# A change to a kernel

A Trainium2 kernel in raw Bass. Each change is traced through the code before it is run; then its result is given, and at the end why.

## The inputs

The reference program's inputs, by name, type and shape:

~~~text
x: float32 [8, 128, 512]
itok_B_0_23: int32 [8]
L0_cond_W: float32 [512, 512]
L0_cond_b: float32 [512]
L0_cond_lora_As: float32 [32, 512, 16]
L0_cond_lora_Bs: float32 [32, 16, 512]
L0_ffn_base_w: float32 [512, 512]
L0_ffn_base_b: float32 [512]
L0_ffn_A: float32 [64, 512]
L0_ffn_B: float32 [16, 512, 64]
L0_ffn_router_w: float32 [16, 512]
~~~

## The kernel

This version passes the check below. Parts that the changes do not touch are left out, as marked.

~~~python
from contextlib import ExitStack
import concourse.bass as bass
from concourse import mybir
F32 = mybir.dt.float32
F32R = mybir.dt.float32r
I32 = mybir.dt.int32
ALU = mybir.AluOpType
ACT = mybir.ActivationFunctionType
AX_X = mybir.AxisListType.X
P = 128
NT = 8
D = 512
KC = D // P
R = 16
RH = 64
E = 16
SMALL = RH + E
W2N = D + SMALL
MVN = R + W2N
MVA = MVN + R
W2H = W2N // 2
MVH = MVN // 2
BANK = 512
GN = E * RH
GC = GN // P
GH = GC // 2
SLOTS = 32
AL = 2 * KC * R
# ... lines 29 to 41 stand in the diff
            return ctx.enter_context(nc.sbuf_tensor(name, shape, dt))
        def bank(name, shape=(P, D)):
            return ctx.enter_context(nc.psum_tensor(name, list(shape), F32))
        def sem(name):
            return ctx.enter_context(nc.semaphore(name))
        xt_raw = sb("xt_raw", [P, NT, KC * P])
        xn = sb("xn", [P, NT, D])
        w_raw_all = sb("w_raw_all", [P, KC * (D + W2N)])
        w_raw = w_raw_all[:, :].rearrange("p (k n) -> p k n", k=KC)
        lora_raw = sb("lora_raw", [P, NT, AL])
        exp_raw_all = sb("exp_raw_all", [P, GC * D])
        exp_raw = exp_raw_all[:, :].rearrange("p (c n) -> p c n", c=GC)
        slot_row = sb("slot_row", [1, NT], I32)
        b1_col = sb("b1_col", [P, KC])
        b2_row = sb("b2_row", [1, D])
        w_hi_all = sb("w_hi_all", [P, KC * (D + W2N)], F32R)
        w_lo_all = sb("w_lo_all", [P, KC * (D + W2N)], F32R)
        w_hi = w_hi_all[:, :].rearrange("p (k n) -> p k n", k=KC)
        w_lo = w_lo_all[:, :].rearrange("p (k n) -> p k n", k=KC)
        lb_hi = sb("lb_hi", [P, KC, NT * R], F32R)
        lb_lo = sb("lb_lo", [P, KC, NT * R], F32R)
        p_hi = sb("p_hi", [P, KC, MVA], F32R)
        p_lo = sb("p_lo", [P, KC, MVA], F32R)
        c_hi = sb("c_hi", [P, W2N], F32R)
        c_lo = sb("c_lo", [P, W2N], F32R)
        bias_part = sb("bias_part", [P, W2N])
        bp_hi = sb("bp_hi", [P, W2N], F32R)
# ... lines 69 to 75 stand in the diff
        x_lo = sb("x_lo", [P, 2, KC, P], F32R)
        ident = sb("ident", [P, P])
# ... lines 78 to 110 stand in the diff
        a_cols = (slice(0, R), slice(MVN, MVA))
        z_lora = (BANK - MVH, BANK + MVH - R)
        z_small = (BANK - MVH + R, BANK - MVH)
        z_base = (z_small[0] + SMALL, z_small[1] + SMALL)
        first_half = ((slice(BANK - MVH, BANK), slice(0, MVH)),
                      (slice(BANK, BANK + MVH), slice(R + MVH, MVA)))
        other_half = ((slice(BANK, BANK + MVH), slice(MVH, MVN)),
                      (slice(BANK - MVH, BANK), slice(R, R + MVH)))
        in_w = [sem(f"in_w{k}") for k in range(KC)]
        in_w2_left = sem("in_w2_left")
        in_w_left = sem("in_w_left")
        in_w2_right = sem("in_w2_right")
        in_slots = sem("in_slots")
        in_lora = sem("in_lora")
        in_b = sem("in_b")
        in_xt = [sem("in_xt_first"), sem("in_xt_next"), sem("in_xt_rest")]
        in_exp = [sem(f"in_exp{q}") for q in range(4)]
        in_xn = [sem("in_xn_first"), sem("in_xn_rest")]
# ... lines 129 to 136 stand in the diff
        wh_done = sem("wh_done")
        wl_first = sem("wl_first")
        wl_done = sem("wl_done")
        lbh_done = sem("lbh_done")
        lbl_done = sem("lbl_done")
        pe_p = sem("pe_p")
        ph_done = sem("ph_done")
        pl_done = sem("pl_done")
        pe_c = sem("pe_c")
        ch_done = sem("ch_done")
        cl_done = sem("cl_done")
        bias_step = sem("bias_step")
        bph_done = sem("bph_done")
        bpl_done = sem("bpl_done")
        pe_bias = sem("pe_bias")
        bh_done = sem("bh_done")
        bl_done = sem("bl_done")
        eh_done = sem("eh_done")
        el_pool_done = sem("el_pool_done")
        el_done = sem("el_done")
# ... lines 157 to 163 stand in the diff
        pe_first = sem("pe_first")
        pe_x = sem("pe_x")
        hh_done = sem("hh_done")
        hl_done = sem("hl_done")
        pe_ht = sem("pe_ht")
        ht_done = sem("ht_done")
        pe_z = sem("pe_z")
        small_done = sem("small_done")
# ... lines 172 to 178 stand in the diff
        den_done = sem("den_done")
# ... lines 180 to 185 stand in the diff
        gh_done = sem("gh_done")
        gl_done = sem("gl_done")
        pe_d = sem("pe_d")
        out_done = sem("out_done")
        block = ctx.enter_context(nc.Block())
        @block.sync
        def _(sp):
            def load_w(k):
                sp.dma_start(w_raw[:, k, :], w_cat[k]).then_inc(in_w[k], 16)
            for cols, landed in ((W2_LEFT, in_w2_left), (W_LEFT, in_w_left), (W2_RIGHT, in_w2_right),
# ... lines 196 to 257 stand in the diff
                sp.wait_ge(out_done, NT + half)
                sp.dma_start(out[NT - 1, :, cols], xn[:, NT - 1, cols]).then_inc(stored, 16)
            sp.wait_ge(stored, 16 * (NT + 1))
        @block.gpsimd
        def _(pool):
            pool.memset(ident[:, :], 0.0).then_inc(consts, 1)
            pool.wait_ge(consts, 1)
            pool.affine_select(out=ident[:, :], in_=ident[:, :], compare_op=ALU.not_equal, fill=1.0,
# ... lines 266 to 277 stand in the diff
                pool.tensor_tensor(x_lo[:, par].rearrange("p k n -> p (k n)"), xt_raw[:, t, :],
                                   x_hi[:, par].rearrange("p k n -> p (k n)").bitcast(F32),
                                   ALU.subtract).then_inc(x_done, 1)
            def lora_a_parts(t):
                cols = a_cols[t % 2]
                la = lora_raw[:, t, 0:KC * R].rearrange("p (k r) -> p k r", k=KC)
                pool.wait_ge(in_lora, 16 * NT)
                if t >= 2:
                    pool.wait_ge(pe_first, t - 1)
                pool.tensor_copy(p_hi[:, :, cols], la).then_inc(lah_done, 1)
                pool.wait_ge(lah_done, t + 1)
                pool.tensor_tensor(p_lo[:, :, cols], la, p_hi[:, :, cols].bitcast(F32),
                                   ALU.subtract).then_inc(x_done, 1)
            def split_experts_lo(q):
                js = slice(q * GC // 4, (q + 1) * GC // 4)
                pool.wait_ge(eh_done, q + 1)
                pool.tensor_tensor(e_lo[:, js, :], exp_raw[:, js, :], e_hi[:, js, :].bitcast(F32),
                                   ALU.subtract).then_inc(el_pool_done, 1)
            x_lo_part(0)
# ... lines 297 to 307 stand in the diff
        def _(act):
            act.wait_ge(in_w_left, 16)
# ... lines 310 to 315 stand in the diff
            def x_hi_part(t):
                par = t % 2
                if t >= 2:
                    act.wait_ge(pe_x, t - 1)
                nc.scalar.activation(x_hi[:, par].rearrange("p k n -> p (k n)"), xt_raw[:, t, :],
                                     ACT.Copy).then_inc(xh_done, 1)
            def split_experts(q):
                js = slice(q * GC // 4, (q + 1) * GC // 4)
                act.wait_ge(in_exp[q], 16)
                nc.scalar.activation(e_hi[:, js, :], exp_raw[:, js, :], ACT.Copy).then_inc(eh_done, 1)
            def folded_hi(n):
                act.wait_ge(pe_p, n + 1)
                nc.scalar.activation(p_hi[:, FOLDS[n], R:MVN], w2_cols(pairs[FOLDS[n]]),
                                     ACT.Copy).then_inc(ph_done, 1)
            def load_experts(q):
                js = slice(q * GC // 4, (q + 1) * GC // 4)
                act.dma_start(exp_raw[:, js, :], experts[:, js, :]).then_inc(in_exp[q], 16)
            act.wait_ge(in_xt[0], 16)
# ... lines 334 to 376 stand in the diff
                if t >= 1:
# ... lines 378 to 392 stand in the diff
                if t >= 2:
# ... lines 394 to 422 stand in the diff
                    x_hi_part(t + 5)
                g_hi(t + 1, 0)
# ... lines 425 to 432 stand in the diff
                    lora_hi(t + 5)
        @block.vector
        def _(dve):
            nc.vector.memset(zeros.bitcast(F32), 0.0).then_inc(warm, 1)
            dve.wait_ge(in_w2_left, 16)
            nc.vector.tensor_copy(w_hi[:, 0, W2_LEFT], w_raw[:, 0, W2_LEFT]).then_inc(wh_first, 1)
            dve.wait_ge(in_w2_right, 16)
            nc.vector.tensor_copy(w_hi[:, 0, W2_RIGHT], w_raw[:, 0, W2_RIGHT]).then_inc(wh_first, 1)
            dve.wait_ge(wh_first, 2)
            nc.vector.tensor_tensor(w_lo[:, 0, D:], w_raw[:, 0, D:], w_hi[:, 0, D:].bitcast(F32),
                                    ALU.subtract).then_inc(wl_first, 1)
            dve.wait_ge(wh_left, 1)
            dve.wait_ge(wh_done, 1)
            nc.vector.tensor_tensor(w_lo[:, 0, 0:D], w_raw[:, 0, 0:D], w_hi[:, 0, 0:D].bitcast(F32),
                                    ALU.subtract).then_inc(wl_done, 1)
            for k in range(1, KC):
                dve.wait_ge(wh_done, k + 1)
                nc.vector.tensor_tensor(w_lo[:, k, :], w_raw[:, k, :], w_hi[:, k, :].bitcast(F32),
                                        ALU.subtract).then_inc(wl_done, 1)
            dve.wait_ge(in_b, 32)
            nc.vector.tensor_scalar(bias_part[:, :], w_raw[:, 0, D:], b1_col[:, 0:1], None,
                                    ALU.mult).then_inc(bias_step, 1)
            for k in range(1, KC):
                dve.wait_ge(bias_step, k)
                nc.vector.scalar_tensor_tensor(out=bias_part[:, :], in0=w_raw[:, k, D:],
                                               scalar=b1_col[:, k:k + 1], in1=bias_part[:, :],
                                               op0=ALU.mult, op1=ALU.add).then_inc(bias_step, 1)
            dve.wait_ge(bias_step, KC)
            nc.vector.tensor_tensor(bias_part[0:1, SMALL:], bias_part[0:1, SMALL:], b2_row[0:1, :],
                                    ALU.add).then_inc(bias_step, 1)
            def folded_lo(n):
                dve.wait_ge(ph_done, n + 1)
                m = FOLDS[n]
                nc.vector.tensor_tensor(p_lo[:, m, R:MVN], w2_cols(pairs[m]),
                                        p_hi[:, m, R:MVN].bitcast(F32), ALU.subtract).then_inc(pl_done, 1)
            def split_experts_lo(q):
                js = slice(q * GC // 4, (q + 1) * GC // 4)
# ... lines 470 to 499 stand in the diff
                dve.wait_ge(pe_z, t + 1)
                if t >= 2:
                    dve.wait_ge(pe_rt, t - 1)
                if t >= 1:
                    dve.wait_ge(exp_done, t)
                nc.vector.tensor_copy(routed[:, par, :],
                                      ps_z[par][:, z_small[par]:z_base[par]]).then_inc(small_done, 1)
                dve.wait_ge(small_done, t + 1)
                nc.vector.tensor_reduce(neg_max[:, :], routed[:, par, RH:SMALL], AX_X, ALU.max,
                                        negate=True).then_inc(max_done, 1)
                dve.wait_ge(in_xn[0 if t < 2 else 1], 16)
# ... lines 511 to 550 stand in the diff
                dve.wait_ge(gh_done, 2 * t + half + 1)
                nc.vector.tensor_tensor(gt_lo[:, t % 2, js, :], g[:, js, :],
                                        gt_hi[:, t % 2, js, :].bitcast(F32),
                                        ALU.subtract).then_inc(gl_done, 1)
            def finish(t):
# ... lines 556 to 579 stand in the diff
                    finish(t - 1)
                weigh(t + 1, 0)
                weigh(t + 1, 1)
                g_lo(t + 1, 0)
                g_lo(t + 1, 1)
                if t + 4 < NT:
                    read_z(t + 4)
                    route(t + 4)
                if t + 5 < NT:
                    lora_lo(t + 5)
            finish(NT - 2)
            for half in range(2):
                cols = slice(half * D // 2, (half + 1) * D // 2)
# ... lines 593 to 597 left out
        def _(pe):
            def mm(out_ap, lhs, rhs, first, last):
                return nc.tensor.matmul(out_ap, lhs, rhs, start=first, stop=last)
            def halves(pair, lo_col, border, lhs, rhs, first, last):
                mm(pair[:, lo_col:BANK], lhs, rhs[:, 0:border], first, last)
                n = rhs.shape[-1] - border
                return mm(pair[:, BANK:BANK + n], lhs, rhs[:, border:], first, last)
# ... lines 605 to 608 left out
            def fold_pass(m, k, lhs, rhs, first, last):
                return halves(pairs[m], BANK - W2H, W2H, lhs[:, k, m * P:(m + 1) * P],
                              rhs[:, k, D:], first, last)
            def fold_first(m, out_cols, cols):
                mm(pairs[m][:, out_cols], w_hi[:, 0, m * P:(m + 1) * P], w_hi[:, 0, cols], True, False)
            pe.wait_ge(wh_first, 1)
            pe.wait_ge(wh_left, 1)
            fold_first(0, slice(BANK - W2H, BANK), W2_LEFT)
            fold_first(1, slice(BANK - W2H, BANK), W2_LEFT)
            pe.wait_ge(wh_first, 2)
            fold_first(0, slice(BANK, BANK + W2H), W2_RIGHT)
            fold_first(1, slice(BANK, BANK + W2H), W2_RIGHT)
# ... lines 621 to 634 left out
                for m in range(KC):
                    fold_pass(m, k, w_hi, w_lo, False, False)
                    fold_pass(m, k, w_lo, w_hi, False, False)
            def fold_last(m):
                fold_pass(m, KC - 1, w_hi, w_hi, False, False)
                fold_pass(m, KC - 1, w_hi, w_lo, False, False)
                fold_pass(m, KC - 1, w_lo, w_hi, False, True).then_inc(pe_p, 1)
            pe.wait_ge(wh_done, KC)
# ... lines 643 to 668 stand in the diff
                out_cols, cols = other_half[t % 2]
                x_side(t, out_cols, cols).then_inc(pe_x, 1)
            def x_side(t, out_cols, cols):
                par = t % 2
                for k in range(KC):
                    if t == 0 and k == 0:
                        pe.wait_ge(pl_done, KC)
                    for n, (lhs, rhs) in enumerate(((x_hi, p_hi), (x_hi, p_lo), (x_lo, p_hi))):
                        last = mm(ps_z[par][:, out_cols], lhs[:, par, k, :], rhs[:, k, cols],
                                  k == 0 and n == 0, k == KC - 1 and n == 2)
                return last
            def lora_transpose(t):
                pe.wait_ge(hh_done, t + 1)
                pe.wait_ge(hl_done, t + 1)
                if t == 0:
# ... lines 684 to 694 stand in the diff
                nc.tensor.matmul(ps_z[par][:, z_small[par]:BANK], ht[:, par, :], c_stack[:, t, 0:border],
                                 start=False, stop=True, skip_group_check=True)
                nc.tensor.matmul(ps_z[par][:, BANK:BANK + W2N - border], ht[:, par, :], c_stack[:, t, border:],
                                 start=False, stop=True, skip_group_check=True).then_inc(pe_z, 1)
            def routing_transpose(t):
# ... lines 700 to 705 stand in the diff
                for c in chunks:
                    if c in (0, GH):
                        pe.wait_ge(gh_done, 2 * t + (1 if c == 0 else 2))
                        pe.wait_ge(gl_done, 2 * t + (1 if c == 0 else 2))
                    for n, (lhs, rhs) in enumerate(((gt_hi, e_hi), (gt_hi, e_lo), (gt_lo, e_hi))):
                        last = mm(out_ap, lhs[:, par, c, :], rhs[:, c, cols],
                                  c == 0 and n == 0, c == GC - 1 and n == 2)
                if chunks[-1] == GC - 1:
                    last.then_inc(pe_d, 1)
            def iteration(t):
                def experts_part(*chunks):
                    experts_product(t, chunks, ps_d[t % 2], slice(0, D))
                if t + 4 < NT:
                    x_other(t + 4)
                if t >= 2:
                    pe.wait_ge(out_done, t - 1)
                experts_part(0)
# ... lines 723 to 730 stand in the diff
                experts_part(6)
                if t + 5 < NT:
                    x_first(t + 5)
                experts_part(7)
            x_first(0)
            x_other(0)
            lora_transpose(0)
            x_first(1)
# ... lines 739 to 742 left out
            lora_product(1)
            routing_transpose(0)
            x_other(2)
            lora_transpose(2)
            x_first(3)
            lora_product(2)
            routing_transpose(1)
            x_other(3)
# ... lines 751 to 760 stand in the diff
            pe.wait_ge(out_done, NT - 2)
            for half in range(2):
                experts_product(NT - 1, range(GC), ps_last[half], slice(half * D // 2, (half + 1) * D // 2))
def kernel(x, itok_B_0_23, L0_cond_W, L0_cond_b, L0_cond_lora_As, L0_cond_lora_Bs, L0_ffn_base_w,
           L0_ffn_base_b, L0_ffn_A, L0_ffn_B, L0_ffn_router_w):
    import numpy as np
    import concourse.bacc as bacc
# ... lines 768 to 774 left out
    w_cat = c(np.concatenate([np.asarray(L0_cond_W), w2], axis=1).reshape(KC, P, D + W2N))
    a = np.asarray(L0_cond_lora_As).reshape(SLOTS, KC, P, R).transpose(0, 2, 1, 3).reshape(SLOTS, P, KC * R)
    b = np.asarray(L0_cond_lora_Bs).reshape(SLOTS, R, KC, P).transpose(0, 3, 2, 1).reshape(SLOTS, P, KC * R)
    tables = c(np.concatenate([a, b], axis=2))
    ex = np.asarray(L0_ffn_B).transpose(0, 2, 1).reshape(GC, P, D)
    arrays = {
        "x_t": x_t, "x_n": x_n, "w_cat": w_cat, "tables": tables,
        "slots": c(np.asarray(itok_B_0_23).reshape(1, NT)),
        "b1": c(np.asarray(L0_cond_b).reshape(KC, P).T), "b2": c(np.asarray(L0_ffn_base_b).reshape(1, D)),
# ... lines 784 to 786 left out
    aps = [nc.dram_tensor(n, v.shape, mybir.dt.from_np(v.dtype), kind="ExternalInput").ap()
           for n, v in arrays.items()]
    out = nc.dram_tensor("out", (NT, P, D), F32, kind="ExternalOutput").ap()
# ... lines 790 to 792 left out
~~~

## The check

Each version is built for the chip and then run in the instruction-level simulator with its race detector on. The run must end, and the outputs must be finite and agree with the reference within bounds. A version can fail by a data race, a semaphore race, a deadlock, NaN or inf, wrong values, a read of memory that it has not written, or a refusal by the build. The simulator fills memory that was never written with NaN and refuses most reads of bytes that still belong to an earlier tile.

## Change 1, to the kernel above

~~~diff
--- before.py
+++ after.py
@@ -29,13 +29,14 @@
 LORA_SCALE = 2.0
 DELTA_SCALE = 0.5
 TOPW_EPS = 1e-6
-HR = 3 * R
-HB = HR + 2
-HT = 66
+HR = 4 * R
+HT = HR + 2
+NB = 3
 FOLDS = (2, 1, 0, 3)
 W_LEFT, W_RIGHT = slice(0, D // 2), slice(D // 2, D)
 W2_LEFT, W2_RIGHT = slice(D, D + W2H), slice(D + W2H, D + W2N)
 WARM_UP = 13
+ACT_TABLES = 2
 def adaln_ffn_kernel(nc, x_t, x_n, w_cat, tables, slots, b1, b2, experts, out):
     with ExitStack() as ctx:
         def sb(name, shape, dt=F32):
@@ -69,7 +70,7 @@
         bp_lo = sb("bp_lo", [P, W2N], F32R)
         bias_hi = sb("bias_hi", [1, W2N], F32R)
         bias_lo = sb("bias_lo", [1, W2N], F32R)
-        c_stack = sb("c_stack", [P, NT, W2N], F32R)
+        c_stack = sb("c_stack", [HT, NT, W2N], F32R)
         e_hi = sb("e_hi", [P, GC, D], F32R)
         e_lo = sb("e_lo", [P, GC, D], F32R)
         x_hi = sb("x_hi", [P, 2, KC, P], F32R)
@@ -78,33 +79,34 @@
         ones = sb("ones", [P, P], F32R)
         zeros = e_hi[:, 0, 0:2 * P]
         h_stack = sb("h_stack", [P, HT])
-        ht = sb("ht", [P, 2, P], F32R)
+        ht = sb("ht", [HT, 2, P], F32R)
         routed = sb("routed", [P, 2, SMALL])
         neg_max = sb("neg_max", [P, 1])
         probs = sb("probs", [P, E + 8])
         prob_sum = sb("prob_sum", [P, 1])
         top8 = sb("top8", [P, 8])
-        chosen = sb("chosen", [P, 8])
-        rest = sb("rest", [P, E + 8])
         picked = sb("picked", [P, E])
         den0 = sb("den0", [P, 1])
         den = sb("den", [P, 1])
         rden = sb("rden", [P, 1])
-        weight_rows = w_raw_all[:, 0:2 * GC * P].rearrange("p (a j n) -> p a j n", a=2, j=GC)
-        hidden = w_raw_all[:, 2 * GC * P:2 * GC * P + 2 * P].rearrange("p (a n) -> p a n", a=2)
+        weight_rows = w_raw_all[:, 0:NB * GC * P].rearrange("p (a j n) -> p a j n", a=NB, j=GC)
+        hidden = w_raw_all[:, NB * GC * P:NB * (GC + 1) * P].rearrange("p (a n) -> p a n", a=NB)
+        weight_cols = w_raw_all[RH:SMALL, NB * (GC + 1) * P:NB * (GC + 2) * P].rearrange(
+            "p (a n) -> p a n", a=NB)
         g = exp_raw_all[:, 0:GC * P].rearrange("p (j n) -> p j n", j=GC)
         gt_hi = w_hi_all[:, 0:2 * GC * P].rearrange("p (a j n) -> p a j n", a=2, j=GC)
         gt_lo = w_lo_all[:, 0:2 * GC * P].rearrange("p (a j n) -> p a j n", a=2, j=GC)
-        spill = nc.dram_tensor("spill", (NT, SMALL, P), F32, kind="Internal").ap()
+        spill = nc.dram_tensor("spill", (NT, 2, GC, P), F32, kind="Internal").ap()
         c_spill = nc.dram_tensor("c_spill", (2, NT, R, W2N), F32, kind="Internal").ap()
         pairs = [bank(f"pair{n}", (P, 2 * BANK)) for n in range(4)]
-        ps_c = pairs[2]
-        ps_b = pairs[1]
+        ps_c = pairs[1]
+        ps_b = pairs[2]
         ps_z = pairs[0:2]
         ps_d = [pairs[2][:, 0:BANK], pairs[2][:, BANK:]]
         ps_warm = pairs[3][:, BANK:BANK + 2 * P]
         ps_ht = pairs[3][0:HT, 0:P]
-        ps_rt = pairs[3][0:SMALL, BANK:BANK + P]
+        ps_rt = pairs[3][0:SMALL, P:2 * P]
+        rest = pairs[3][:, BANK:BANK + E + 8]
         ps_last = [ps_d[1][:, 0:D // 2], pairs[0][:, 0:D // 2]]
         def w2_cols(ps):
             return ps[:, BANK - W2H:BANK + W2H]
@@ -129,8 +131,9 @@
         stacked = [sem("stacked_first"), sem("stacked_second"), sem("stacked_rest")]
         stacked_bias = sem("stacked_bias")
         c_spilled = sem("c_spilled")
-        spilled = sem("spilled")
-        spread = [sem("spread_even"), sem("spread_odd")]
+        spilled = [sem(f"spilled{n}") for n in range(NB)]
+        doubled = [sem(f"doubled{n}") for n in range(NB)]
+        spread = [sem(f"spread{n}") for n in range(NB)]
         stored = sem("stored")
         wh_first = sem("wh_first")
         wh_left = sem("wh_left")
@@ -157,7 +160,6 @@
         warm = sem("warm")
         pe_warm = sem("pe_warm")
         consts = sem("consts")
-        stack_zeroed = sem("stack_zeroed")
         xh_done = sem("xh_done")
         lah_done = sem("lah_done")
         x_done = sem("x_done")
@@ -172,7 +174,7 @@
         max_done = sem("max_done")
         exp_done = sem("exp_done")
         top_done = sem("top_done")
-        chosen_done = sem("chosen_done")
+        top_cut = sem("top_cut")
         rest_done = sem("rest_done")
         picked_done = sem("picked_done")
         den0_done = sem("den0_done")
@@ -180,6 +182,7 @@
         rden_done = sem("rden_done")
         weights_done = sem("weights_done")
         pe_rt = sem("pe_rt")
+        wc_done = sem("wc_done")
         rt_done = sem("rt_done")
         acc_done = sem("acc_done")
         g_done = sem("g_done")
@@ -196,62 +199,52 @@
                                  (W_RIGHT, in_w[0])):
                 sp.dma_start(w_raw[:, 0, cols], w_cat[0, :, cols]).then_inc(landed, 16)
             sp.dma_start(slot_row[:, :], slots).then_inc(in_slots, 16)
-            load_w(1)
-            sp.dma_start(b1_col[:, :], b1).then_inc(in_b, 16)
-            load_w(2)
-            sp.dma_start(b2_row[:, :], b2).then_inc(in_b, 16)
-            load_w(3)
+            for k in range(1, KC):
+                load_w(k)
             sp.dma_start(xt_raw[:, 0:2, :], x_t[:, 0:2, :]).then_inc(in_xt[0], 16)
             sp.wait_ge(in_slots, 16)
-            for t in range(NT):
+            for t in range(NT - ACT_TABLES):
                 slot = sp.value_load(slot_row[0:1, t:t + 1], min_val=0, max_val=SLOTS - 1)
                 src = tables[bass.ds(slot, 1), :, :].rearrange("o p n -> p (o n)")
                 sp.dma_start(lora_raw[:, t, :], src).then_inc(in_lora, 16)
-            def stack(t):
-                for n, part in ((0, c_hi), (2, c_hi), (1, c_lo)):
-                    if n == 1:
-                        sp.wait_ge(cl_done, 1)
-                    sp.dma_start(c_stack[n * R:(n + 1) * R, t, :].bitcast(F32),
-                                 part[t * R:(t + 1) * R, :].bitcast(F32)).then_inc(stacked[t], 16)
-            sp.wait_ge(stack_zeroed, 1)
-            sp.wait_ge(ch_done, 1)
-            stack(0)
-            sp.wait_ge(bh_done, 1)
-            sp.wait_ge(bl_done, 1)
-            for n, part in ((0, bias_hi), (1, bias_lo)):
+                if t == 0:
+                    sp.dma_start(b1_col[:, :], b1).then_inc(in_b, 16)
+                    sp.dma_start(b2_row[:, :], b2).then_inc(in_b, 16)
+            for n, (part, done) in enumerate(((bias_hi, bh_done), (bias_lo, bl_done))):
+                sp.wait_ge(done, 1)
                 sp.dma_start(c_stack[HR + n:HR + n + 1, :, :].bitcast(F32),
                              part[0:1, :].unsqueeze(1).to_broadcast([1, NT, W2N]).bitcast(F32)
                              ).then_inc(stacked_bias, 16)
-            stack(1)
-            for n, part in ((0, c_hi), (1, c_lo)):
-                sp.dma_start(c_spill[n].rearrange("t r n -> (t r) n"),
-                             part[:, :].bitcast(F32)).then_inc(c_spilled, 16)
+            for part, done, rows in ((c_hi, ch_done, 0), (c_lo, cl_done, 2)):
+                sp.wait_ge(done, 1)
+                for n in range(rows, rows + 2):
+                    sp.dma_start(c_stack[n * R:(n + 1) * R, 0, :].bitcast(F32),
+                                 part[0:R, :].bitcast(F32)).then_inc(stacked[0], 16)
             sp.wait_ge(c_spilled, 32)
-            for n, part in ((0, 0), (1, 1), (2, 0)):
-                sp.dma_start(c_stack[n * R:(n + 1) * R, 2:NT, :].bitcast(F32),
-                             c_spill[part, 2:NT].rearrange("t r n -> r t n")).then_inc(stacked[2], 16)
+            for ts, landed in ((slice(1, 2), stacked[1]), (slice(2, NT), stacked[2])):
+                for n in range(4):
+                    sp.dma_start(c_stack[n * R:(n + 1) * R, ts, :].bitcast(F32),
+                                 c_spill[n // 2, ts].rearrange("t r n -> r t n")).then_inc(landed, 16)
             def spread_routing(t):
-                par = t % 2
+                b = t % NB
                 sp.wait_ge(rt_done, t + 1)
-                sp.dma_start(spill[t], hidden[0:SMALL, par, :]).then_inc(spilled, 16)
-                sp.wait_ge(spilled, 16 * (t + 1))
-                if t >= 2:
-                    sp.wait_ge(g_done, 2 * (t - 2) + 2)
-                weights = spill[t, RH:SMALL, :].rearrange("(j a) n -> a j n", a=2)
+                sp.dma_start(hidden[RH:P, b, :], hidden[0:RH, b, :]).then_inc(doubled[b], 16)
+                sp.wait_ge(spilled[b], 16 * (t // NB + 1))
+                if t >= NB:
+                    sp.wait_ge(g_done, 2 * (t - NB) + 2)
                 for a in range(2):
-                    sp.dma_start(weight_rows[a * RH:(a + 1) * RH, par, :, :],
-                                 weights[a].partition_broadcast(RH)).then_inc(spread[par], 16)
-                sp.dma_start(hidden[RH:P, par, :], spill[t, 0:RH, :]).then_inc(spread[par], 16)
+                    sp.dma_start(weight_rows[a * RH:(a + 1) * RH, b, :, :],
+                                 spill[t, a].partition_broadcast(RH)).then_inc(spread[b], 16)
             def store(t):
                 sp.wait_ge(out_done, t + 1)
                 sp.dma_start(out[t], xn[:, t, :]).then_inc(stored, 16)
-            spread_routing(0)
-            spread_routing(1)
+            for t in range(NB):
+                spread_routing(t)
             for t in range(NT - 1):
                 if t >= 1:
                     store(t - 1)
-                if t + 2 < NT:
-                    spread_routing(t + 2)
+                if t + NB < NT:
+                    spread_routing(t + NB)
             store(NT - 2)
             for half in range(2):
                 cols = slice(half * D // 2, (half + 1) * D // 2)
@@ -266,12 +259,7 @@
                                base=0, pattern=[[-1, P]], channel_multiplier=1).then_inc(consts, 1)
             pool.memset(ones[:, :].bitcast(F32), 1.0).then_inc(consts, 1)
             pool.memset(probs[:, E:E + 8], -1.0).then_inc(consts, 1)
-            pool.memset(chosen[:, 2:8], -1.0).then_inc(consts, 1)
-            pool.memset(h_stack[:, HR:HB], 1.0).then_inc(consts, 1)
-            pool.memset(h_stack[:, HB:HT], 0.0).then_inc(consts, 1)
-            pool.memset(ht[:, :, :].rearrange("p a n -> p (a n)").bitcast(F32), 0.0).then_inc(consts, 1)
-            pool.memset(c_stack[:, :, :].rearrange("p t n -> p (t n)").bitcast(F32),
-                        0.0).then_inc(stack_zeroed, 1)
+            pool.memset(h_stack[:, HR:HT], 1.0).then_inc(consts, 1)
             def x_lo_part(t):
                 par = t % 2
                 pool.wait_ge(xh_done, t + 1)
@@ -297,11 +285,13 @@
             lora_a_parts(0)
             lora_a_parts(1)
             x_lo_part(1)
-            split_experts_lo(0)
             x_lo_part(2)
             lora_a_parts(2)
-            split_experts_lo(1)
-            for t in range(3, NT):
+            split_experts_lo(2)
+            x_lo_part(3)
+            lora_a_parts(3)
+            split_experts_lo(3)
+            for t in range(4, NT):
                 x_lo_part(t)
                 lora_a_parts(t)
         @block.scalar
@@ -310,6 +300,11 @@
             nc.scalar.activation(w_hi[:, 0, W_LEFT], w_raw[:, 0, W_LEFT], ACT.Copy).then_inc(wh_left, 1)
             act.wait_ge(in_w[0], 16)
             nc.scalar.activation(w_hi[:, 0, W_RIGHT], w_raw[:, 0, W_RIGHT], ACT.Copy).then_inc(wh_done, 1)
+            act.wait_ge(in_slots, 16)
+            for t in range(NT - ACT_TABLES, NT):
+                slot = act.value_load(slot_row[0:1, t:t + 1], min_val=0, max_val=SLOTS - 1)
+                src = tables[bass.ds(slot, 1), :, :].rearrange("o p n -> p (o n)")
+                act.dma_start(lora_raw[:, t, :], src).then_inc(in_lora, 16)
             for k in range(1, KC):
                 act.wait_ge(in_w[k], 16)
                 nc.scalar.activation(w_hi[:, k, :], w_raw[:, k, :], ACT.Copy).then_inc(wh_done, 1)
@@ -334,43 +329,48 @@
             x_hi_part(0)
             x_hi_part(1)
             load_experts(0)
+            load_experts(1)
             act.dma_start(xt_raw[:, 2:4, :], x_t[:, 2:4, :]).then_inc(in_xt[1], 16)
+            load_experts(2)
             act.dma_start(xn[:, 0:2, :], x_n[:, 0:2, :]).then_inc(in_xn[0], 16)
-            for q in range(1, 4):
-                load_experts(q)
+            load_experts(3)
             act.dma_start(xt_raw[:, 4:NT, :], x_t[:, 4:NT, :]).then_inc(in_xt[2], 16)
             act.dma_start(xn[:, 2:NT, :], x_n[:, 2:NT, :]).then_inc(in_xn[1], 16)
+            act.wait_ge(bias_step, KC + 1)
+            nc.scalar.activation(bp_hi[:, :], bias_part[:, :], ACT.Copy).then_inc(bph_done, 1)
             folded_hi(0)
             act.wait_ge(in_lora, 16 * NT)
             nc.scalar.activation(lb_hi[:, :, :].rearrange("p k (t r) -> p t k r", t=NT),
                                  lora_raw[:, :, KC * R:AL].rearrange("p t (k r) -> p t k r", k=KC),
                                  ACT.Copy).then_inc(lbh_done, 1)
-            folded_hi(1)
-            act.wait_ge(bias_step, KC + 1)
-            nc.scalar.activation(bp_hi[:, :], bias_part[:, :], ACT.Copy).then_inc(bph_done, 1)
-            folded_hi(2)
-            folded_hi(3)
+            for n in range(1, KC):
+                folded_hi(n)
+            act.wait_ge(pe_bias, 1)
+            nc.scalar.activation(bias_hi[:, :], w2_cols(ps_b)[0:1, :], ACT.Copy).then_inc(bh_done, 1)
             act.wait_ge(pe_warm, 1)
             split_experts(0)
+            split_experts(1)
             act.wait_ge(pe_c, 1)
             nc.scalar.activation(c_hi[:, :], w2_cols(ps_c), ACT.Copy).then_inc(ch_done, 1)
-            act.wait_ge(pe_bias, 1)
-            nc.scalar.activation(bias_hi[:, :], w2_cols(ps_b)[0:1, :], ACT.Copy).then_inc(bh_done, 1)
+            for n, (part, done) in enumerate(((c_hi, ch_done), (c_lo, cl_done))):
+                act.wait_ge(done, 1)
+                act.dma_start(c_spill[n].rearrange("t r n -> (t r) n"),
+                              part[:, :].bitcast(F32)).then_inc(c_spilled, 16)
+            h_parts = h_stack[:, 0:HR].rearrange("p (a b r) -> p a b r", a=2, b=2)
             def lora_hi(t):
                 z = z_lora[t % 2]
                 act.wait_ge(pe_first, t + 1)
                 if t >= 1:
                     act.wait_ge(pe_ht, t)
                 src = ps_z[t % 2][:, z:z + R].unsqueeze(1).to_broadcast([P, 2, R])
-                dst = h_stack[:, 0:2 * R].rearrange("p (a r) -> p a r", a=2).bitcast(F32R)
-                nc.scalar.activation(dst, src, ACT.Copy, scale=LORA_SCALE).then_inc(hh_done, 1)
+                nc.scalar.activation(h_parts[:, :, 0, :].bitcast(F32R), src, ACT.Copy, scale=LORA_SCALE).then_inc(hh_done, 1)
             def lora_t(t):
                 act.wait_ge(pe_ht, t + 1)
                 if t >= 2:
                     act.wait_ge(pe_z, t - 1)
                 else:
-                    act.wait_ge(consts, 8)
-                nc.scalar.activation(ht[0:HT, t % 2, :], ps_ht, ACT.Copy).then_inc(ht_done, 1)
+                    act.wait_ge(consts, 5)
+                nc.scalar.activation(ht[:, t % 2, :], ps_ht, ACT.Copy).then_inc(ht_done, 1)
             def exps(t):
                 act.wait_ge(small_done, t + 1)
                 act.wait_ge(max_done, t + 1)
@@ -378,15 +378,20 @@
                     act.wait_ge(picked_done, t)
                     act.wait_ge(den0_done, t)
                 else:
-                    act.wait_ge(consts, 8)
+                    act.wait_ge(consts, 5)
                 nc.scalar.activation(probs[:, 0:E], routed[:, t % 2, RH:SMALL], ACT.Exp,
                                      bias=neg_max[:, 0:1],
                                      accum_out=prob_sum[:, 0:1]).then_inc(exp_done, 1)
             def routing_rows(t):
+                b = t % NB
                 act.wait_ge(pe_rt, t + 1)
-                if t >= 2:
-                    act.wait_ge(g_done, 2 * (t - 2) + 2)
-                nc.scalar.activation(hidden[0:SMALL, t % 2, :], ps_rt, ACT.Copy).then_inc(rt_done, 1)
+                if t >= NB:
+                    act.wait_ge(spilled[b], 16 * (t // NB))
+                    act.wait_ge(g_done, 2 * (t - NB) + 2)
+                nc.scalar.activation(weight_cols[:, b, :], ps_rt[RH:SMALL, :], ACT.Copy).then_inc(wc_done, 1)
+                nc.scalar.activation(hidden[0:RH, b, :], ps_rt[0:RH, :], ACT.Copy).then_inc(rt_done, 1)
+                act.wait_ge(wc_done, t + 1)
+                act.dma_start(spill[t].rearrange("a j n -> (a j) n"), weight_cols[:, b, :]).then_inc(spilled[b], 16)
             def g_hi(t, half):
                 js = slice(half * GH, (half + 1) * GH)
                 act.wait_ge(g_done, 2 * t + half + 1)
@@ -394,29 +399,29 @@
                     act.wait_ge(pe_d, t - 1)
                 nc.scalar.activation(gt_hi[:, t % 2, js, :], g[:, js, :], ACT.Copy).then_inc(gh_done, 1)
             lora_hi(0)
-            split_experts(1)
+            split_experts(2)
             act.wait_ge(in_xt[1], 16)
             lora_t(0)
             x_hi_part(2)
             lora_hi(1)
             exps(0)
             lora_t(1)
-            split_experts(2)
+            split_experts(3)
             x_hi_part(3)
             lora_hi(2)
             routing_rows(0)
             exps(1)
+            act.wait_ge(in_xt[2], 16)
             lora_t(2)
-            split_experts(3)
-            act.wait_ge(in_xt[2], 16)
             x_hi_part(4)
             lora_hi(3)
             routing_rows(1)
             exps(2)
             lora_t(3)
+            lora_hi(4)
             g_hi(0, 0)
             g_hi(0, 1)
-            lora_hi(4)
+            routing_rows(2)
             exps(3)
             for t in range(NT - 1):
                 if t + 5 < NT:
@@ -425,8 +430,8 @@
                 g_hi(t + 1, 1)
                 if t + 4 < NT:
                     lora_t(t + 4)
-                if t + 2 < NT:
-                    routing_rows(t + 2)
+                if t + NB < NT:
+                    routing_rows(t + NB)
                 if t + 4 < NT:
                     exps(t + 4)
                 if t + 5 < NT:
@@ -470,30 +475,31 @@
                 dve.wait_ge(eh_done, q + 1)
                 nc.vector.tensor_tensor(e_lo[:, js, :], exp_raw[:, js, :], e_hi[:, js, :].bitcast(F32),
                                         ALU.subtract).then_inc(el_done, 1)
+            dve.wait_ge(bph_done, 1)
+            nc.vector.tensor_tensor(bp_lo[:, :], bias_part[:, :], bp_hi[:, :].bitcast(F32),
+                                    ALU.subtract).then_inc(bpl_done, 1)
             folded_lo(0)
             dve.wait_ge(lbh_done, 1)
             nc.vector.tensor_tensor(lb_lo[:, :, :].rearrange("p k (t r) -> p t k r", t=NT),
                                     lora_raw[:, :, KC * R:AL].rearrange("p t (k r) -> p t k r", k=KC),
                                     lb_hi[:, :, :].rearrange("p k (t r) -> p t k r", t=NT).bitcast(F32),
                                     ALU.subtract).then_inc(lbl_done, 1)
-            folded_lo(1)
-            folded_lo(2)
-            dve.wait_ge(bph_done, 1)
-            nc.vector.tensor_tensor(bp_lo[:, :], bias_part[:, :], bp_hi[:, :].bitcast(F32),
-                                    ALU.subtract).then_inc(bpl_done, 1)
-            folded_lo(3)
+            for n in range(1, KC):
+                folded_lo(n)
+            dve.wait_ge(bh_done, 1)
+            nc.vector.tensor_tensor(bias_lo[:, :], w2_cols(ps_b)[0:1, :], bias_hi[:, :].bitcast(F32),
+                                    ALU.subtract).then_inc(bl_done, 1)
             dve.wait_ge(ch_done, 1)
             nc.vector.tensor_tensor(c_lo[:, :], w2_cols(ps_c), c_hi[:, :].bitcast(F32),
                                     ALU.subtract).then_inc(cl_done, 1)
-            dve.wait_ge(bh_done, 1)
-            nc.vector.tensor_tensor(bias_lo[:, :], w2_cols(ps_b)[0:1, :], bias_hi[:, :].bitcast(F32),
-                                    ALU.subtract).then_inc(bl_done, 1)
+            h_parts = h_stack[:, 0:HR].rearrange("p (a b r) -> p a b r", a=2, b=2)
             def lora_lo(t):
                 z = z_lora[t % 2]
                 dve.wait_ge(hh_done, t + 1)
                 nc.vector.scalar_tensor_tensor(
-                    out=h_stack[:, 2 * R:3 * R].bitcast(F32R), in0=ps_z[t % 2][:, z:z + R],
-                    scalar=LORA_SCALE, in1=h_stack[:, 0:R],
+                    out=h_parts[:, :, 1, :].bitcast(F32R),
+                    in0=ps_z[t % 2][:, z:z + R].unsqueeze(1).to_broadcast([P, 2, R]),
+                    scalar=LORA_SCALE, in1=h_parts[:, :, 0, :],
                     op0=ALU.mult, op1=ALU.subtract).then_inc(hl_done, 1)
             def read_z(t):
                 par = t % 2
@@ -511,40 +517,42 @@
                 nc.vector.tensor_tensor(xn[:, t, :], ps_z[par][:, z_base[par]:z_base[par] + D], xn[:, t, :],
                                         ALU.add).then_inc(acc_done, 1)
             def route(t):
-                dve.wait_ge(consts, 8)
+                dve.wait_ge(consts, 5)
                 dve.wait_ge(exp_done, t + 1)
                 nc.vector.max(top8[:, :], probs[:, :]).then_inc(top_done, 1)
                 dve.wait_ge(top_done, t + 1)
-                nc.vector.tensor_copy(chosen[:, 0:2], top8[:, 0:2]).then_inc(chosen_done, 1)
+                nc.vector.memset(top8[:, 2:8], -1.0).then_inc(top_cut, 1)
                 nc.vector.tensor_scalar(den0[:, :], prob_sum[:, :], TOPW_EPS, top8[:, 0:1],
                                         ALU.mult, ALU.add).then_inc(den0_done, 1)
-                dve.wait_ge(chosen_done, t + 1)
-                nc.vector.match_replace(rest[:, :], chosen[:, :], probs[:, :], 0.0).then_inc(rest_done, 1)
+                dve.wait_ge(top_cut, t + 1)
+                nc.vector.match_replace(rest, top8[:, :], probs[:, :], 0.0).then_inc(rest_done, 1)
                 dve.wait_ge(den0_done, t + 1)
-                nc.vector.tensor_scalar(den[:, :], den0[:, :], top8[:, 1:2], 1.0 / DELTA_SCALE,
+                nc.vector.tensor_scalar(den[:, :], den0[:, :], top8[:, 1:2], -1.0 / DELTA_SCALE,
                                         ALU.add, ALU.mult).then_inc(den_done, 1)
                 dve.wait_ge(rest_done, t + 1)
-                nc.vector.tensor_tensor(picked[:, :], probs[:, 0:E], rest[:, 0:E],
+                nc.vector.tensor_tensor(picked[:, :], rest[:, 0:E], probs[:, 0:E],
                                         ALU.subtract).then_inc(picked_done, 1)
                 dve.wait_ge(den_done, t + 1)
                 nc.vector.reciprocal(rden[:, :], den[:, :]).then_inc(rden_done, 1)
                 dve.wait_ge(picked_done, t + 1)
                 dve.wait_ge(rden_done, t + 1)
-                nc.vector.tensor_scalar(routed[:, t % 2, RH:SMALL], picked[:, :], rden[:, 0:1], None,
-                                        ALU.mult).then_inc(weights_done, 1)
+                nc.vector.tensor_scalar(routed[:, t % 2, RH:SMALL].rearrange("p (a j) -> p j a", a=2),
+                                        picked[:, :].rearrange("p (j a) -> p j a", a=2), rden[:, 0:1],
+                                        None, ALU.mult).then_inc(weights_done, 1)
             def weigh(t, half):
-                par = t % 2
+                b = t % NB
                 js = slice(half * GH, (half + 1) * GH)
                 if half == 0:
-                    dve.wait_ge(spread[par], 48 * (t // 2 + 1))
+                    dve.wait_ge(doubled[b], 16 * (t // NB + 1))
+                    dve.wait_ge(spread[b], 32 * (t // NB + 1))
                     if t == 0:
                         dve.wait_ge(el_done, 2)
                         dve.wait_ge(el_pool_done, 2)
                 if t >= 1:
                     dve.wait_ge(gh_done, 2 * (t - 1) + half + 1)
                     dve.wait_ge(gl_done, 2 * (t - 1) + half + 1)
-                nc.vector.tensor_tensor(g[:, js, :], weight_rows[:, par, js, :],
-                                        hidden[:, par, :].unsqueeze(1).to_broadcast([P, GH, P]),
+                nc.vector.tensor_tensor(g[:, js, :], weight_rows[:, b, js, :],
+                                        hidden[:, b, :].unsqueeze(1).to_broadcast([P, GH, P]),
                                         ALU.mult).then_inc(g_done, 1)
             def g_lo(t, half):
                 js = slice(half * GH, (half + 1) * GH)
@@ -556,24 +564,24 @@
                 dve.wait_ge(pe_d, t + 1)
                 dve.wait_ge(acc_done, t + 1)
                 nc.vector.tensor_tensor(xn[:, t, :], ps_d[t % 2], xn[:, t, :], ALU.add).then_inc(out_done, 1)
+            split_experts_lo(0)
             lora_lo(0)
+            split_experts_lo(1)
             read_z(0)
             lora_lo(1)
             route(0)
             read_z(1)
             lora_lo(2)
             route(1)
-            split_experts_lo(2)
             read_z(2)
             lora_lo(3)
             route(2)
-            split_experts_lo(3)
+            lora_lo(4)
             weigh(0, 0)
             weigh(0, 1)
             g_lo(0, 0)
             g_lo(0, 1)
             read_z(3)
-            lora_lo(4)
             route(3)
             for t in range(NT - 1):
                 if t >= 1:
@@ -643,26 +651,26 @@
             pe.wait_ge(wl_done, KC)
             for m in FOLDS:
                 fold_last(m)
+            pe.wait_ge(consts, 5)
+            pe.wait_ge(bph_done, 1)
+            pe.wait_ge(bpl_done, 1)
+            pe.wait_ge(pl_done, 1)
+            halves(ps_b, BANK - W2H, W2H, ones[:, :], bp_hi[:, :], True, False)
+            halves(ps_b, BANK - W2H, W2H, ones[:, :], bp_lo[:, :], False, True).then_inc(pe_bias, 1)
             pe.wait_ge(lbh_done, 1)
             pe.wait_ge(lbl_done, 1)
-            pe.wait_ge(pl_done, 1)
+            pe.wait_ge(pl_done, 2)
             for k in range(KC):
                 for n, (lhs, rhs) in enumerate(((lb_hi, w_hi), (lb_hi, w_lo), (lb_lo, w_hi))):
                     last = halves(ps_c, BANK - W2H, W2H, lhs[:, k, :], rhs[:, k, D:],
                                   k == 0 and n == 0, k == KC - 1 and n == 2)
             last.then_inc(pe_c, 1)
-            pe.wait_ge(consts, 8)
-            pe.wait_ge(bph_done, 1)
-            pe.wait_ge(bpl_done, 1)
-            pe.wait_ge(pl_done, 2)
-            halves(ps_b, BANK - W2H, W2H, ones[:, :], bp_hi[:, :], True, False)
-            halves(ps_b, BANK - W2H, W2H, ones[:, :], bp_lo[:, :], False, True).then_inc(pe_bias, 1)
             def x_first(t):
                 pe.wait_ge(x_done, 2 * t + 2)
                 if t >= 2:
                     pe.wait_ge(acc_done, t - 1)
                 elif t == 1:
-                    pe.wait_ge(bl_done, 1)
+                    pe.wait_ge(cl_done, 1)
                 out_cols, cols = first_half[t % 2]
                 x_side(t, out_cols, cols).then_inc(pe_first, 1)
             def x_other(t):
@@ -684,11 +692,13 @@
                     pe.wait_ge(pl_done, KC)
                 else:
                     pe.wait_ge(ht_done, t)
+                if t >= 2:
+                    pe.wait_ge(rt_done, t - 1)
                 nc.tensor.transpose(ps_ht, h_stack[:, :], ident[:, :]).then_inc(pe_ht, 1)
             def lora_product(t):
                 par = t % 2
                 pe.wait_ge(ht_done, t + 1)
-                pe.wait_ge(stacked[min(t, 2)], 48)
+                pe.wait_ge(stacked[min(t, 2)], 64)
                 if t == 0:
                     pe.wait_ge(stacked_bias, 32)
                 border = BANK - z_small[par]
@@ -700,6 +710,7 @@
                 pe.wait_ge(weights_done, t + 1)
                 if t >= 1:
                     pe.wait_ge(rt_done, t)
+                pe.wait_ge(ht_done, min(t + 2, NT))
                 nc.tensor.transpose(ps_rt, routed[:, t % 2, :], ident[:, :]).then_inc(pe_rt, 1)
             def experts_product(t, chunks, out_ap, cols):
                 par = t % 2
@@ -723,8 +734,8 @@
                 if t + 4 < NT:
                     lora_transpose(t + 4)
                 experts_part(1, 2, 3)
-                if t + 2 < NT:
-                    routing_transpose(t + 2)
+                if t + NB < NT:
+                    routing_transpose(t + NB)
                 experts_part(4, 5)
                 if t + 4 < NT:
                     lora_product(t + 4)
@@ -751,10 +762,11 @@
             lora_transpose(3)
             x_first(4)
             lora_product(3)
+            routing_transpose(2)
             pe.wait_ge(eh_done, 4)
             pe.wait_ge(el_done, 2)
             pe.wait_ge(el_pool_done, 2)
-            pe.wait_ge(cl_done, 1)
+            pe.wait_ge(bl_done, 1)
             for t in range(NT - 1):
                 iteration(t)
             pe.wait_ge(acc_done, NT - 1)
~~~

### Trace

1. Hunks in the diff's order.
   - Constants: HR=64, HT=66, NB=3, ACT_TABLES=2.
   - `c_stack` and `ht` shrink to 66 rows. `chosen` goes, and `rest` moves to PSUM in `pairs[3]`, second bank.
   - `weight_rows` and `hidden` get three slots, and `weight_cols` is new, all over `w_raw_all`. `spill` becomes (NT,2,GC,P).
   - `ps_c` and `ps_b` swap pairs. `ps_rt` moves into the bank of `ps_ht`.
   - Semaphores: `spilled`, `doubled` and `spread` by slot, `top_cut`, `wc_done`; `stack_zeroed` goes.
   - SP: table loads shared with ACT, new stacking, new routing spread. Pool: fewer memsets, new split order.
   - ACT: table loads, `c_spill` and `spill` DMAs, new order. DVE: bias first, two-block `lora_lo`, signs in `route`, new order.
   - PE: bias product before C product, new transpose waits, routing transposes one tile later.

2. Overlay sizes. GC=8 and W2N=592, so `w_raw_all` has 4*1104=4416 columns. `weight_rows` ends at 3072, `hidden` at 3456, `weight_cols` at 3840. Are old `w_raw` readers finished? The first overlay write is `routing_rows(0)` after `pe_rt`, which follows `weights_done` from DVE. DVE has by then done its own part of `w_hi` and every `w_lo` and bias step, and it had waited `wh_left` and `wh_done` for ACT's `w_hi` copies. The SP writes follow `rt_done`. Ordered.

3. Unwritten rows, now that the zero memsets are gone. `h_stack` columns 0:64 come from `lora_hi` (b=0) and `lora_lo` (b=1), and 64:66 from the ones memset. `ht` is written on all 66 rows by the copy of `ps_ht`. `c_stack` rows 0:64 come from four 16-row DMAs per range, and 64 and 65 from the bias DMAs. All K=66 rows are filled. `stacked[...]` at 64 equals four DMAs of 16 in each of the three ranges, and `stacked_bias` at 32 equals two.

4. Values of the stack. The h blocks are hi, lo, hi, lo; the c blocks are hi, hi, lo, lo. The sum is the full (hi+lo)(hi+lo). `c_spill[n // 2, ts]` gives hi, hi, lo, lo too. The `lora_lo` operands are all [P,2,R], with one PSUM tensor input.

5. `consts`: ident, affine_select, ones, probs, h_stack make 5, so every wait of 5 is the full count.

6. Swapped pairs. FOLDS starts 2, 1, so `pl_done` 1 frees `pairs[2]` for `ps_b` and `pl_done` 2 frees `pairs[1]` for `ps_c`. Next writers: `x_first(1)` into `pairs[1]` waits `cl_done`, and c_lo itself follows `ch_done`. The experts write `pairs[2]` after `bl_done`, which follows `bh_done`. Both readers are covered.

7. `ps_ht` and `ps_rt` now share a bank. Can PE write one while ACT reads the other? The Trainium skill (PSUM page) says such a pairing on one bank and quadrant is a collision even at disjoint columns. `routing_transpose(0)` waits `ht_done` 2, and transposes 0 and 1 are the only ones before it. `lora_transpose(2)` waits `rt_done` 1. `routing_transpose(1)` waits `ht_done` 3; `lora_transpose(3)` waits `rt_done` 2. In iteration 0, `lora_transpose(4)` needs `rt_done` 3 and `routing_transpose(3)` needs `ht_done` 5. At iteration 3 these are 6 and 8, and in iteration 4 `min(9, 8)` gives 8. Every alternation is covered.

8. `rt_done` sits on the second of two ACT reads of `ps_rt`. Does it cover the `weight_cols` read? The skill's PSUM page calls the ScalarE queue strict FIFO, and the kernel's cumulative counts (`gh_done` by half) already take completions in order. The `spill` DMA itself is preceded by `act.wait_ge(wc_done, t + 1)`.

9. Slot reuse, t=3, b=0. ACT waits `spilled[0]` 16 and `g_done` 2 before overwriting `weight_cols` and `hidden`. `weigh(0)` had waited `doubled[0]` 16, so the doubling DMA is finished. SP waits `rt_done` 4, then `spilled[0]` 32, then `g_done` 2 before rewriting `weight_rows`. `weigh(3)` waits `doubled[0]` 32 and `spread[0]` 64. At t=7, b=1: `spilled` 32 then 48, `g_done` 10, `doubled` 48, `spread` 96. Increments for tile t+3 start only after `weigh(t)` has passed its waits, so no wait mixes two uses.

10. Routing layout. Expert 2j+a goes to column a*8+j, row (a j) of `weight_cols`, then `spill[t, a]`, then partitions a*64 onward of `weight_rows`. This matches the old "(j a)" split.

11. `route`. top8 keeps two values, with -1 in the other six before `match_replace`. Only DVE uses the second bank of `pairs[3]` then; the folds there ended before `folded_lo(3)`. The `rest - probs` subtraction has one PSUM input, and the fp32 write is legal. picked is negative, den carries -2, so the weight is positive. den reads `top8[:, 1:2]`, outside the memset. The next `match_replace` follows the `picked_done` wait.

12. Can the early queues block? ACT waits `bias_step` 5 (1+3+1) before `folded_hi(0)`; DVE gets there needing only `w_hi` and `in_b`. ACT then needs `pe_bias`, `pe_c` and `cl_done`; DVE does bias_lo and then c_lo, needing `bh_done` and `ch_done`, both earlier on ACT. SP waits in the same bias-then-C order. No cycle.

13. Prologue. ACT's `lora_hi(4)` needs `pe_first` 5, so `acc_done` 3 from `read_z(2)`, ahead of `lora_lo(4)` on DVE, and `pe_ht` 4, so `rt_done` 2, ahead on ACT. `routing_rows(2)` follows `g_hi(0)`, whose inputs need only routing 0. Pool's split 2 needs `eh_done` 3 and split 3 needs 4; both ACT copies precede the tile work that depends on them. PE lines 739-742 are unseen and unchanged.

14. Loop. In iteration t, `lora_transpose(t+4)` needs `routing_rows(t+2)`, from ACT's previous turn. `routing_transpose(t+3)` needs `route(t+3)`, from DVE's previous turn, and `lora_t(t+4)`, which ACT issues before `routing_rows(t+3)`. SP's `spread_routing(t+3)` follows `store(t-1)`, and `weigh(t+3)` comes two DVE turns later. It drains to t=6.

15. Table loads: eight DMAs, six from SP and two from ACT, with every reader waiting for 128. Each engine waits `in_slots` first. e_lo quarters: DVE does 0 and 1, Pool 2 and 3, matching the waits of 2 and 2. SBUF shrinks.

16. Weighing: no fault followed through. The riskiest new access is the shared transpose bank; `pe.wait_ge(ht_done, min(t + 2, NT))` and `pe.wait_ge(rt_done, t - 1)` close it. The remaining doubt is a builder rule on `match_replace` into PSUM, or the left-out PE lines. The forecast is a pass.

Verdict before the run: it passes the check (chance of passing: 83 in 100).

### Result

The version passed the check. It also gave the right result on a Trainium2 chip.

## Why change 1 passed

A near version failed with a data race:

~~~text
PsumBankConflict: PSUM bank conflict (core 0): DVE WRITE(pair3) and the earlier PE WRITE(pair3) both use PSUM bank 6, partitions 0-31, and nothing orders them: the earlier instruction is PE instruction #189 and engine DVE is only synchronized with PE instructions through #176.
Prior Instruction I-1180 :  PE Matmult wait:S[ht_done]>=1 out=[dt.float32@pair3_set:[[1024, 66], [1, 128]]] in=[dt.float32@ident_set:[[128, 128], [1, 128]], dt.float32@h_stack_set:[[66, 128], [1, 66]]] start_tensor_calc=True stop_tensor_calc=True is_transpose=True tile_size=(128, 128) tile_position=(0, 0)  update:S[pe_ht]++1
[cut]
~~~

From that version to this one (the hunks that bear on the fault; 3 others are left out):

~~~diff
--- before.py
+++ after.py
@@ -106,6 +106,6 @@
         ps_warm = pairs[3][:, BANK:BANK + 2 * P]
         ps_ht = pairs[3][0:HT, 0:P]
-        ps_rt = pairs[3][0:SMALL, BANK:BANK + P]
-        rest = pairs[3][:, 2 * P:2 * P + E + 8]
+        ps_rt = pairs[3][0:SMALL, P:2 * P]
+        rest = pairs[3][:, BANK:BANK + E + 8]
         ps_last = [ps_d[1][:, 0:D // 2], pairs[0][:, 0:D // 2]]
         def w2_cols(ps):
@@ -693,4 +693,6 @@
                 else:
                     pe.wait_ge(ht_done, t)
+                if t >= 2:
+                    pe.wait_ge(rt_done, t - 1)
                 nc.tensor.transpose(ps_ht, h_stack[:, :], ident[:, :]).then_inc(pe_ht, 1)
             def lora_product(t):
@@ -709,4 +711,5 @@
                 if t >= 1:
                     pe.wait_ge(rt_done, t)
+                pe.wait_ge(ht_done, min(t + 2, NT))
                 nc.tensor.transpose(ps_rt, routed[:, t % 2, :], ident[:, :]).then_inc(pe_rt, 1)
             def experts_product(t, chunks, out_ap, cols):
~~~

The risk is in `pairs[3]`, which holds two PE transposes and, new here, the DVE output `rest`. In the near version `rest` began at column `2 * P`, in the same 2 KiB bank as `ps_ht`. Its message reports a DVE write and an earlier PE write, both in bank 6, with nothing ordering them. The PE instruction is a transpose of `h_stack` that waits `ht_done` >= 1, which fits `lora_transpose(1)`. The DVE side is likely `match_replace` into `rest`, the only printed DVE write into that pair. The columns did not overlap. The deciding rule, in the message and in the Trainium skill's PSUM page, is that two engines conflict by bank and quadrant.

Here `rest = pairs[3][:, BANK:BANK + E + 8]` puts DVE alone in the second bank once the folds are read. In exchange `ps_rt` moves beside `ps_ht`, so PE could write one while ACT reads the other. `pe.wait_ge(ht_done, min(t + 2, NT))` holds a routing transpose until ACT has copied `ps_ht`. `pe.wait_ge(rt_done, t - 1)` holds a lora transpose until ACT has copied `ps_rt`. The shared bank without those two waits was not run.

The trace in hindsight. The forecast was right. Steps 7 and 11 decided it: 7 closes the bank that PE and ACT share, and 11 closes the new bank of `rest`, whose earlier place, beside `ps_ht`, failed in the near version.

Step 12 is false in "needing only `w_hi` and `in_b`": DVE also waits `in_w2_left` and `in_w2_right`, loads that SP starts without waiting.

Step 13 is false in "whose inputs need only routing 0": `weigh(0, 0)` also waits `el_done` 2 and `el_pool_done` 2, and stands behind `route(2)` on DVE. All of these can be met first, so no cycle follows.

Step 1's "routing transposes one tile later" holds for the tile index in the loop only: a given tile's transpose now comes an iteration earlier, and `routing_transpose(2)` moves into the prologue. Step 15's "every reader waiting for 128" holds for DVE's `lb_lo` only through `lbh_done`, which follows ACT's wait.

Step 7's "the only ones before it" rests on left-out PE lines, and step 8 partly on the kernel's own habit. The result settles step 16's doubt: the build accepts `match_replace` into PSUM, and the left-out lines did no harm.

To carry over. When a PSUM view moves into another bank, list every engine that reads or writes that whole bank in the same quadrants, not just those columns, and find a wait that orders each access after the other engines' earlier ones.
